# A change to a kernel

A Trainium2 kernel in raw Bass. Each change is traced through the code before it is run; then its result is given, and at the end why.

## The inputs

From the reference program:

~~~python
kernel_name = 'mk_seq_preln_d1_jaxref_r8_dae108'
_drawn_inputs = setup_inputs
def setup_inputs(seed: int=0):
    np.random.seed(seed)
    _w = jnp.asarray
    def _L0_attn_setup():
        import jax, jax.numpy as jnp
        import numpy as np
        HIDDEN = 512
        HEADS = 32
        D_K = HIDDEN // HEADS
        key = jax.random.key(seed)
        ks = jax.random.split(key, 5)
        scale = 1.0 / np.sqrt(HIDDEN)
        x = jax.random.normal(ks[0], (2, 256, HIDDEN), dtype=jnp.float32)
        w_q = jax.random.uniform(ks[1], (HIDDEN, HIDDEN), jnp.float32, -scale, scale)
        w_k = jax.random.uniform(ks[2], (HIDDEN, HIDDEN), jnp.float32, -scale, scale)
        w_v = jax.random.uniform(ks[3], (HIDDEN, HIDDEN), jnp.float32, -scale, scale)
        w_o = jax.random.uniform(ks[4], (HIDDEN, HIDDEN), jnp.float32, -scale, scale)
        return {'x': x, 'w_q': w_q, 'w_k': w_k, 'w_v': w_v, 'w_o': w_o}
    _L0_attn_in = _L0_attn_setup()
    def _L0_ffn_setup():
        import jax, jax.numpy as jnp
        import numpy as np
        H, F, E, K = (512, 800, 8, 2)
        B, S = (1, 64)
        key = jax.random.key(seed)
        k0, k1, k2, k3, k4 = jax.random.split(key, 5)
        x = jax.random.normal(k0, (B, S, H), dtype=jnp.float32)
        gate_w = jax.random.normal(k1, (E, H), dtype=jnp.float32) * 0.02
        w1 = jax.random.normal(k2, (E, F, H), dtype=jnp.float32) * 0.02
        w3 = jax.random.normal(k3, (E, F, H), dtype=jnp.float32) * 0.02
        w2 = jax.random.normal(k4, (E, H, F), dtype=jnp.float32) * 0.02
        return {'x': x, 'gate_w': gate_w, 'w1': w1, 'w2': w2, 'w3': w3}
    _L0_ffn_in = _L0_ffn_setup()
    _d = {'L0_attn_x': _L0_attn_in['x'], 'L0_attn_w_q': _L0_attn_in['w_q'], 'L0_attn_w_k': _L0_attn_in['w_k'], 'L0_attn_w_v': _L0_attn_in['w_v'], 'L0_attn_w_o': _L0_attn_in['w_o'], 'L0_ffn_gate_w': _L0_ffn_in['gate_w'], 'L0_ffn_w1': _L0_ffn_in['w1'], 'L0_ffn_w2': _L0_ffn_in['w2'], 'L0_ffn_w3': _L0_ffn_in['w3']}
    _x0 = _d['L0_attn_x']
    _d['L0_attn_x'] = jax.random.normal(jax.random.fold_in(jax.random.key(seed), 1), (2, 512, 512), dtype=_x0.dtype)
    del _x0
    return _d
def setup_inputs(seed=0):
    import zlib
    import numpy as np
    out = dict(_drawn_inputs(seed))
    spreads = {}
    factors = {'L0_attn_w_q': 5.831,
     'L0_attn_w_k': 4.907,
     'L0_attn_w_v': 3.023,
     'L0_attn_w_o': 3.0,
     'L0_ffn_gate_w': 3.956,
     'L0_ffn_w1': 3.502,
     'L0_ffn_w2': 3.421,
     'L0_ffn_w3': 3.413}
    for name, (base, spread) in spreads.items():
        noise = np.random.default_rng([zlib.crc32(name.encode()), seed]).standard_normal(out[name].shape)
        drawn = base * np.exp(spread * noise) if base else spread * noise
        out[name] = jnp.asarray(drawn.astype(out[name].dtype))
    for name, factor in factors.items():
        out[name] = (out[name] * factor).astype(out[name].dtype)
    return out
~~~

## The kernel

This version passes the check below. Parts that the changes do not touch are left out, as marked.

~~~python
import concourse.bass as bass
from concourse import mybir
from contextlib import ExitStack
P = 128
B, S, HID = 2, 512, 512
NH, D = 32, 16
T = B * S
NT = T // P
TPB = S // P
HC = HID // P
E, F, TOPK = 8, 800, 2
FC = -(-F // P)
FTAIL = F - (FC - 1) * P
STACK = 3 * FTAIL
GH = 4
NG = B * NH // GH
UNITS = 8
PROD = 3
ROWS = PROD * D
HALF = 64
RING = 4
SUBS = 3
CAP_0 = 2 * P
CAP = 302
STEP = 12
CAP_MORE = 2 * P
CAPS = [CAP_0] + [CAP - STEP * n for n in range(E - 1)]
EXTRA = 7
MT = E + EXTRA
THIRDS = sum(c > 2 * P for c in CAPS)
LAST = E - 1
AHEAD = 28
FILL = {57: (0, 0, 2), 58: (0, 2, 3), 59: (0, 3, 4), 60: (1, 0, 1), 61: (1, 1, 2), 62: (1, 2, 3), 63: (1, 3, 4)}
MORE_AT = SUBS * LAST + 2
NSUB = MORE_AT + 2 * EXTRA
UNIT = 2 * HC * P
TUNIT = 2 * HC * FTAIL
NU = FC
LOADS = ((0, 2), (2, 4), (4, NU))
W13 = (FC - 1) * UNIT + TUNIT
PARTS = 3
EPS = 1e-5
def moe_layer(nc: bass.Bass, x, wq, wk, wv, wo, gw, w13, w2, w2t, out):
# ... lines 44 to 46 left out
    ALU, ACT, AX = mybir.AluOpType, mybir.ActivationFunctionType, mybir.AxisListType
    xn2_dram = nc.dram_tensor("xn2_rows", [1 + T, HID], f32, kind="Internal").ap()
    ctx = ExitStack()
    with ctx:
        def sem(name):
            return ctx.enter_context(nc.semaphore(name))
        def sb(c, name, shape, dt=f32):
            return c.enter_context(nc.sbuf_tensor(name, shape, dt))
# ... lines 55 to 66 left out
        sub_of = sb(ctx, "sub_of", [P, NSUB])
        full_at = sb(ctx, "full_at", [P, E, SUBS])
        key_bias = sb(ctx, "key_bias", [P, E])
        cap_bias = sb(ctx, "cap_bias", [P, E])
# ... lines 71 to 78 left out
        q_hi = sb(proj, "q_hi", [P, NT, S], f32r)
        q_lo = sb(proj, "q_lo", [P, NT, S], f32r)
        k_hi = sb(proj, "k_hi", [P, NT, S], f32r)
        k_lo = sb(proj, "k_lo", [P, NT, S], f32r)
        o_all = q_hi[:, :, :].bitcast(f32)
        wo_sb = q_lo[:, 0:HC, :].bitcast(f32)
        w_raw = [t[:, HC:2 * HC, :].bitcast(f32) for t in (q_lo, k_lo, k_hi)]
        att = ExitStack()
        q_shape, k_shape = [P, 4, S], [P, 4, S]
        q0 = sb(att, "q_stack0", q_shape, f32r)
        k0 = sb(att, "k_stack0", k_shape, f32r)
        v_ones = sb(att, "v_ones", [P, NT, NH, D, 2])
        sum_rec = sb(att, "sum_rec", [P, 2, GH * S // P])
        rec_row = sb(att, "rec_row", [P, S])
        pro = ExitStack()
        w_hi, w_lo = zip(*((sb(pro, f"w{n}_hi", [P, HC, HID], f32r), sb(pro, f"w{n}_lo", [P, HC, HID], f32r))
                           for n in "qkv"))
        pro.close()
        q1 = sb(att, "q_stack1", q_shape, f32r)
        k1 = sb(att, "k_stack1", k_shape, f32r)
        q2 = sb(att, "q_stack2", q_shape, f32r)
        k2 = sb(att, "k_stack2", k_shape, f32r)
        q3 = sb(att, "q_stack3", q_shape, f32r)
        k3 = sb(att, "k_stack3", k_shape, f32r)
        qs, ks = (q0, q1, q2, q3), (k0, k1, k2, k3)
        pro = ExitStack()
# ... lines 105 to 107 left out
        pro.close()
        probs_t = sb(att, "probs_t", [P, 2, GH, S])
        o_raw = sb(att, "o_raw", [P, 2, S])
        rec_all = sb(att, "rec_all", [P, S])
        o_norm = sb(att, "o_norm", [P, 2, S])
        att.close()
        proj.close()
        tail = ExitStack()
# ... lines 116 to 197 left out
        ps4 = ctx.enter_context(nc.psum_tensor("ps4", [P, 4, 512], f32))
        ps2 = ctx.enter_context(nc.psum_tensor("ps2", [P, 2, 512], f32))
        ps_o = ctx.enter_context(nc.psum_tensor("ps_o", [P, 512], f32))
        ps_m = ctx.enter_context(nc.psum_tensor("ps_m", [P, 512], f32))
        banks = [ps4[:, i, :] for i in range(4)] + [ps2[:, i, :] for i in range(2)] + [ps_o[:, :], ps_m[:, :]]
        NB = len(banks)
# ... lines 204 to 221 left out
        s_jd = sem("s_jd")
        s_stack = [sem(f"s_stack{r}") for r in range(RING)]
        s_row = [sem(f"s_row{r}") for r in range(4)]
        s_ones = sem("s_ones")
        s_sn = sem("s_sn")
        s_mx = sem("s_mx")
        s_mt = sem("s_mt")
        s_mr = sem("s_mr")
        s_st = sem("s_st")
        s_ex = sem("s_ex")
        s_pv = sem("s_pv")
        s_or = sem("s_or")
        s_so = [sem(f"s_so{r}") for r in range(2)]
        s_rc = sem("s_rc")
        s_rb = sem("s_rb")
        s_sh = sem("s_sh")
        s_on = sem("s_on")
        s_oc = [sem(f"s_oc{r}") for r in range(2)]
        s_zero, s_zt = sem("s_zero"), sem("s_zt")
        s_tail = sem("s_tail")
        s_init = sem("s_init")
        s_rows = sem("s_rows")
        s_rank_0, s_hot_0, s_inv_0 = (sem(n) for n in ("s_rank_0", "s_hot_0", "s_inv_0"))
        s_sorted, s_xt_0, s_xh_0, s_xl_0 = (sem(n) for n in ("s_sorted", "s_xt_0", "s_xh_0", "s_xl_0"))
        s_hot, s_inv, s_where = sem("s_hot"), sem("s_inv"), sem("s_where")
        s_heavy, s_invw, s_weight = sem("s_heavy"), sem("s_invw"), sem("s_weight")
        s_op, s_res, s_xn2, s_t2, s_t2e, s_lg = (sem(n) for n in ("s_op", "s_res", "s_xn2", "s_t2", "s_t2e", "s_lg"))
        s_lsh, s_lex, s_pick, s_rank, s_slot = (sem(n) for n in ("s_lsh", "s_lex", "s_pick", "s_rank", "s_slot"))
# ... lines 250 to 253 left out
        s_lo2 = [sem(f"s_lo2_{h}") for h in range(3)]
        s_xg = [sem(f"s_xg{m}") for m in range(SUBS)]
        s_xt, s_xh, s_xl = (sem(n) for n in ("s_xt", "s_xh", "s_xl"))
        s_ug, s_up, s_silu, s_act = (sem(n) for n in ("s_ug", "s_up", "s_silu", "s_act"))
# ... lines 258 to 260 left out
        s_last = sem("s_last")
        s_add = [sem(f"s_add{m}") for m in range(SUBS)]
        s_now, s_sent = sem("s_now"), sem("s_sent")
        N_CONST = 18
# ... lines 265 to 285 left out
        def job_read(eng, n):
            if jobs[n][0] in "tqk":
                eng.wait_ge(s_jd, d_count[n])
            eng.wait_ge(s_ja, a_count[n])
        def head_at(g, j, rows):
            at, slot, row = (g // 2) % RING, 2 * (g % 2) + j // 2, HALF * (j % 2)
            return [t[at][row:row + rows, slot, :] for t in (qs, ks)]
        def scores_at(u2):
            pair, par = divmod(u2, 2)
            slot, qt = divmod(pair, TPB)
            return 2 * slot + par, qt, par * 2 * TPB + slot * TPB + qt
# ... lines 297 to 311 left out
        def group_done(a, b):
            if a is not None and a % TPB == 1:
                return a // TPB + 1
            return NG - 1 if b == TPB * (NG - 2) + 1 else None
# ... lines 316 to 318 left out
        def tiles_taken(eng):
            eng.wait_ge(s_slot, 1)
            return eng.value_load(more_i[0:1, 0:1], min_val=0, max_val=EXTRA) + E
        def cap_of(i):
            return CAPS[i] if isinstance(i, int) else CAP_MORE
        def subs_of(i):
            return -(-cap_of(i) // P)
        def rows_of_sub(i, m):
            return min(P, cap_of(i) - m * P)
        def thirds(i):
            return sum(subs_of(n) == SUBS for n in range(i)) if isinstance(i, int) else THIRDS
        def subs_ahead(i):
            return 2 * i + thirds(i)
        def sub_at(i):
            return SUBS * i if isinstance(i, int) else 2 * (i - E) + MORE_AT
        def by_rows(i):
            return subs_of(i) == 2
        def rows_tiles(i):
            return sum(by_rows(n) for n in range(i)) if isinstance(i, int) else i - THIRDS
        def downs_done(eng, i):
            if not isinstance(i, int) or i and by_rows(i - 1):
                eng.wait_ge(s_last, 2 * rows_tiles(i))
            elif i:
                eng.wait_ge(s_down, HC * thirds(i))
        def y_bank(i, m):
            return ps2[:, m, :] if by_rows(i) else (ps_o[:, :], ps2[:, 0, :], ps2[:, 1, :])[m]
        def landed(i, m):
            return i if m < 2 else thirds(i)
        def unit_at(u):
            return u * UNIT, UNIT if u < NU - 1 else TUNIT
        def rows_bank(i, m):
            return (ps_m[:, :], ps2[:, 0, :], ps2[:, 1, :])[m] if isinstance(i, int) and i == 0 else (
                ps_m[:, :], ps_o[:, :])[m % 2]
        def max_bank(g, what):
            return max_banks[turn_of[g, what] % 3]
        def max_bank_free(eng, g, what):
            n = turn_of[g, what] - 3
            if n >= 0:
                before, what = turns[n]
                if what in ("maxima", "projection", "router"):
                    eng.wait_ge({"maxima": s_mr, "projection": s_res, "router": s_t2e}[what], before + 1)
                else:
                    eng.wait_ge(s_mx, before * 16 + what + 1)
        lg_banks = (ps_o[:, :], ps4[:, 2, :], ps4[:, 3, :])
        block = ctx.enter_context(nc.Block())
        @block.sync
        def _(sp):
            x_t = x.rearrange("(n p) h -> p n h", p=P)
            for half, done in ((0, s_x[0]), (1, s_x_more)):
                at = slice(half * TPB // 2, (half + 1) * TPB // 2)
                sp.dma_start(x_sb[:, at, :], x_t[:, at, :]).then_inc(done, 16)
            wq_c = wq.rearrange("p (c e) -> p c e", c=HC)
            sp.dma_start(w_raw[0][:, :, 0:P], wq_c[:, :, 0:P]).then_inc(s_wq0, 16)
            sp.dma_start(w_raw[0][:, :, P:HID], wq_c[:, :, P:HID]).then_inc(s_w[0], 16)
            for to, w, done in zip(w_raw[1:], (wk, wv), s_w[1:]):
                sp.dma_start(to, w.rearrange("p (c e) -> p c e", c=HC)).then_inc(done, 16)
            sp.dma_start(x_sb[:, TPB:NT, :], x_t[:, TPB:NT, :]).then_inc(s_x[1], 16)
            sp.wait_ge(s_zero, 3)
            for m in range(SUBS):
                sp.dma_start(out[T + m * P:T + (m + 1) * P, :], rec_row[:, :]).then_inc(s_init, 16)
            sp.dma_start(xn2_dram[0:1, :], rec_row[0:1, :]).then_inc(s_rows, 16)
            def ready(pair):
                if pair != 1:
                    sp.wait_ge(s_ones, min(pair + 1, RING))
                if pair >= RING:
                    sp.wait_ge(s_st, UNITS * (2 * (pair - RING) + 2))
                sp.wait_ge(s_jd, d_count[n_of["k", pair // HC, pair % HC]])
            def stack(pair, pars, kinds):
                at = pair % RING
                for par in pars:
                    for part, (qsrc, ksrc) in enumerate(((q_hi, k_hi), (q_lo, k_hi), (q_hi, k_lo))):
                        dst = slice(HALF * par + D * part, HALF * par + D * (part + 1))
                        for kind in kinds:
                            to, frm = (qs, qsrc) if kind == "q" else (ks, ksrc)
                            sp.dma_start(to[at][dst, :, :].bitcast(f32),
                                         frm[HALF * par:HALF * (par + 1), pair, :].bitcast(f32)).then_inc(s_stack[at], 16)
            for s in range(-4, NG + 2):
                g = s + 1
                if 0 <= g < NG:
                    sp.wait_ge(s_mr, g + 1)
                    for par in range(2):
                        row = HALF * par + ROWS
                        sp.dma_start(qs[(g // 2) % RING][row:row + 1, 2 * (g % 2):2 * (g % 2) + 2, :].bitcast(f32)
                                     .rearrange("a p (t c) -> a (p t) c", c=P),
                                     max_rows[8 * par:8 * par + 8, g % 2, :].bitcast(f32)).then_inc(s_row[g % 4], 16)
                g = s - 2
                if 0 <= g < NG:
                    sp.wait_ge(s_rc, g + 1)
                    if g >= 1:
                        sp.wait_ge(s_sh, g)
                    sp.dma_start(rec_row[1:P:2 * D, :], sum_rec[:, g % 2, :]).then_inc(s_rb, 16)
                g = s - 1
                if 0 <= g < NG:
                    sp.wait_ge(s_or, g + 1)
                    if g >= 2:
                        sp.wait_ge(s_rb, 16 * (g - 1))
                    sp.dma_start(sum_rec[:, g % 2, :], o_raw[1:P:2 * D, g % 2, :]).then_inc(s_so[g % 2], 16)
                if s in (-4, -3) or s >= 2:
                    pair = (s + 4) // 2 if s < 0 else (s + 6) // 2
                    if pair < NG // 2:
                        if s % 2 == 0:
                            ready(pair)
                        stack(pair, [s % 2], "qk")
                elif s == 0:
                    ready(3)
                    stack(3, range(2), "qk")
                elif s == -2:
                    sp.wait_ge(s_ones, 2)
                    ready(1)
                    stack(1, range(2), "q")
# ... lines 429 to 433 left out
                if g >= 0:
                    sp.wait_ge(s_on, g + 1)
                    sp.dma_start(o_all[64 * (g % 2):64 * (g % 2) + 64, g // 2, :],
                                 o_norm[0:P:2, g % 2, :]).then_inc(s_oc[g % 2], 16)
# ... lines 438 to 441 left out
                if s in (NG - 2, NG - 1):
                    b = s - (NG - 2)
                    sp.wait_ge(s_st, UNITS * (NG - 2))
                    sp.dma_start(x1[:, b * TPB:(b + 1) * TPB, :], x_t[:, b * TPB:(b + 1) * TPB, :]).then_inc(s_x[b], 16)
            sp.wait_ge(s_pv, TPB * NG)
            sp.wait_ge(s_on, NG)
            def of_tile(i):
                return (sp.value_load(tile_i[0:1, bass.ds(i, 1)], min_val=0, max_val=E - 1),
                        sp.value_load(new_i[0:1, bass.ds(i, 1)], min_val=0, max_val=1))
            def load13(q, e, cond):
                u0, u1 = LOADS[q]
                at = slice(unit_at(u0)[0], sum(unit_at(u1 - 1)))
                sp.dma_start(w13_sb[:, at], w13[bass.ds(e, 1), :, at].rearrange("a p n -> (a p) n"),
                             cond=cond).then_inc(s_w13[q], 16)
            def load2(e, cond):
                sp.dma_start(w2_sb[:, 0:FC - 1, :].rearrange("p c f -> p (c f)"),
                             w2[bass.ds(e, 1), :, :].rearrange("a p n -> (a p) n"), cond=cond).then_inc(s_w2, 16)
                sp.dma_start(w2_sb[0:STACK, FC - 1, :],
                             w2t[bass.ds(e, 1), :, :].broadcast_to([3, FTAIL, HID]), cond=cond).then_inc(s_w2, 16)
            def ahead(i):
                e, new = of_tile(i)
                for q, (_, u1) in enumerate(LOADS):
                    sp.wait_ge(s_lo13, NU * (i - 1) + u1)
                    load13(q, e, new)
                if isinstance(i, int) and i == 1:
                    for m in range(subs_of(1)):
                        sp.wait_ge(s_xg[m], 16 * (landed(1, m) + 1))
                    sp.dma_start(out[0:T, :].rearrange("(n p) h -> p n h", p=P), x1[:, :, :]).then_inc(s_init, 16)
                for h in range(3):
                    sp.wait_ge(s_lo2[h], i)
                load2(e, new)
            for q in range(len(LOADS)):
                load13(q, 0, None)
            for b in range(B):
                sp.wait_ge(s_xn2, TPB * (b + 1))
                sp.dma_start(xn2_dram[1:1 + T, :].rearrange("(n p) h -> p n h", p=P)[:, b * TPB:(b + 1) * TPB, :],
                             xn2[:, b * TPB:(b + 1) * TPB, :]).then_inc(s_rows, 16)
            for m in range(subs_of(0)):
                sp.wait_ge(s_xg[m], 16)
            sp.wait_ge(s_tail, 1)
            load2(0, None)
            sp.wait_ge(s_slot, 1)
            for i in range(1, E):
                ahead(i)
            n = tiles_taken(sp)
            with sp.Fori(E, MT) as i:
                with sp.If(i < n):
                    ahead(i)
        @block.gpsimd
        def _(pool):
            pool.memset(idle_b[:, :], 1.0).then_inc(s_idle, 1)
            pool.memset(ident[:, :], 0.0).then_inc(s_zero, 1)
            pool.memset(before_b[:, :], 1.0).then_inc(s_zero, 1)
            pool.memset(rec_row[:, :], 0.0).then_inc(s_zero, 1)
            pool.wait_ge(s_zero, 3)
            pool.affine_select(out=ident[:, :], in_=ident[:, :], compare_op=ALU.not_equal, fill=1.0,
                               base=0, pattern=[[-1, P]], channel_multiplier=1).then_inc(s_const, 1)
            pool.affine_select(out=before_b[:, :], in_=before_b[:, :], compare_op=ALU.is_gt, fill=0.0,
                               base=0, pattern=[[1, P]], channel_multiplier=-1).then_inc(s_const, 1)
            pool.memset(ones_b[:, :], 1.0).then_inc(s_const, 1)
            pool.wait_ge(s_xn, TPB)
            pool.memset(v_ones[:, :, :, :, 1], 1.0).then_inc(s_const, 1)
            def prepare(r):
                pool.memset(ks[r][:, :, :].bitcast(f32), 1.0).then_inc(s_ones, 1)
            prepare(0)
            pool.iota(e_of[:, :, :], pattern=[[0, NT], [1, E]], base=0, channel_multiplier=0,
# ... lines 508 to 512 left out
            pool.iota(sub_of[:, :], pattern=[[1, NSUB]], base=0, channel_multiplier=0,
                      allow_small_or_imprecise_dtypes=True).then_inc(s_const, 1)
            pool.iota(full_at[:, :, :], pattern=[[0, E], [CAP_MORE, SUBS]], base=0, channel_multiplier=0,
                      allow_small_or_imprecise_dtypes=True).then_inc(s_const, 1)
            pool.iota(key_bias[:, 1:E], pattern=[[-1, E - 1]], base=E - 1, channel_multiplier=0,
# ... lines 518 to 523 left out
            pool.iota(token_parts[:, 1, :, :], pattern=[[0, TOPK], [0, NT]], base=1, channel_multiplier=1,
                      allow_small_or_imprecise_dtypes=True).then_inc(s_const, 1)
            pool.iota(dump_1[:, 0:SUBS * LAST].rearrange("p (t m) -> p t m", m=SUBS), pattern=[[0, LAST], [P, SUBS]],
                      base=T + 1, channel_multiplier=1, allow_small_or_imprecise_dtypes=True).then_inc(s_const, 1)
            pool.iota(dump_1[:, SUBS * LAST:NSUB].rearrange("p (t m) -> p t m", m=2), pattern=[[0, EXTRA + 1], [P, 2]],
                      base=T + 1, channel_multiplier=1, allow_small_or_imprecise_dtypes=True).then_inc(s_const, 1)
            pool.memset(gw_pad[:, :, :], 0.0).then_inc(s_gz, 1)
            pool.memset(e_before[:, :, :], 1.0).then_inc(s_zt, 1)
            pool.wait_ge(s_zt, 1)
            pool.affine_select(out=e_before[:, :, :], in_=e_before[:, :, :], compare_op=ALU.is_gt, fill=0.0,
                               base=0, pattern=[[1, E], [-1, E]], channel_multiplier=0).then_inc(s_const, 1)
            pool.wait_ge(s_job, n_of["q", 1, HC - 1] + 1)
            prepare(1)
            pool.wait_ge(s_job, n_of["k", 1, HC - 1] + 1)
            prepare(2)
            pool.wait_ge(s_job, len(jobs))
            prepare(3)
            for g in range(NG - 1):
                pool.wait_ge(s_sh, g + 1)
                if g >= 2:
                    pool.wait_ge(s_oc[g % 2], 16 * (g // 2))
                pool.tensor_tensor(o_norm[:, g % 2, :], o_raw[:, g % 2, :], rec_all[:, :],
                                   ALU.mult).then_inc(s_on, 1)
                if g == 10:
                    pool.wait_ge(s_wo, 16)
                    for c in range(HC):
                        pool.tensor_copy(wo_hi[:, c, :], wo_sb[:, c, :]).then_inc(s_woh, 1)
                    for c in range(HC):
                        pool.wait_ge(s_woh, c + 1)
                        pool.tensor_tensor(wo_lo[:, c, :], wo_sb[:, c, :], wo_hi[:, c, :].bitcast(f32),
                                           ALU.subtract).then_inc(s_wol, 1)
                if g % 2 == 1:
# ... lines 556 to 560 left out
                    pool.tensor_tensor(o_lo[:, c, :], o_all[:, c, :], o_hi[:, c, :].bitcast(f32),
                                       ALU.subtract).then_inc(s_ol, 1)
            pool.wait_ge(s_pv, TPB * NG)
            pool.memset(w2_sb[:, FC - 1, :], 0.0).then_inc(s_tail, 1)
            def gather(at, i):
                for m in range(subs_of(i)):
                    rows = rows_of_sub(i, m)
                    pool.indirect_dma_start(
                        out=xg[0:rows, m, :], out_offset=None, in_=xn2_dram[:, :],
                        in_offset=bass.IndirectOffsetOnAxis(ap=at[0:rows, m:m + 1], axis=0)).then_inc(s_xg[m], 16)
            def rows_in(i, count):
                n = subs_of(i)
                pool.tensor_copy(from_now[:, 0:n], from_row[:, bass.ds(sub_at(i), n)]).then_inc(s_now, 1)
                pool.wait_ge(s_now, count)
                pool.tensor_tensor(carrier[:, SUBS:], dump_1[:, 0:1], dump_1[:, 0:1], ALU.add)
                gather(from_now, i)
            def add_rows(i, count):
                n = subs_of(i)
                pool.tensor_copy(to_now[:, 0:n], to_row[:, bass.ds(sub_at(i), n)]).then_inc(s_now, 1)
                pool.wait_ge(s_now, count)
                for m in range(n):
                    rows = rows_of_sub(i, m)
                    pool.wait_ge(s_ye, subs_ahead(i) + m + 1)
                    pool.tensor_tensor(carrier[:, m:m + 1], dump_1[:, 0:1], dump_1[:, 0:1], ALU.add)
                    pool.indirect_dma_start(
                        out=out[:, :], out_offset=bass.IndirectOffsetOnAxis(ap=to_now[0:rows, m:m + 1], axis=0),
                        in_=y_sb[0:rows, m, :], in_offset=None, compute_op=ALU.add).then_inc(s_add[m], 16)
            def added(i):
                for m in range(SUBS):
                    count = landed(i, m)
                    if not (isinstance(count, int) and count == 0):
                        pool.wait_ge(s_add[m], 16 * count)
            pool.wait_ge(s_where, 1)
            pool.wait_ge(s_rows, 16 * (1 + B))
            gather(from_row_0, 0)
            pool.tensor_tensor(carrier[:, SUBS:], dump_1[:, 0:1], dump_1[:, 0:1], ALU.add).then_inc(s_sent, 1)
            pool.wait_ge(s_where, 2)
            pool.wait_ge(s_xt, subs_ahead(1))
            rows_in(1, 1)
            for i in range(E):
# ... lines 601 to 603 left out
                if i == 0:
                    pool.wait_ge(s_where, 3)
                    pool.wait_ge(s_init, 16 * (SUBS + 1))
                added(i)
                add_rows(i, 2 * i + 3 if i < E - 2 else E + i)
# ... lines 609 to 615 left out
        @block.tensor
        def _(pe):
            def three(o, x_hi, x_lo, w_hi, w_lo, start, stop):
                pe.matmul(o, x_hi, w_hi, start=start, stop=False)
                pe.matmul(o, x_hi, w_lo, start=False, stop=False)
                return pe.matmul(o, x_lo, w_hi, start=False, stop=stop)
            def pv(g, kc):
                if not 0 <= g < NG:
                    return
                pe.wait_ge(s_ex, UNITS * g + 2 * (kc + 1))
                if kc == 0 and g >= 1:
                    pe.wait_ge(s_or, g)
                for j in range(GH):
                    last = pe.matmul(ps_o[32 * j:32 * j + 32, :],
                                     v_ones[:, (g // 8) * TPB + kc, (g % 8) * GH + j, :, :].rearrange("p d o -> p (d o)"),
                                     probs_t[:, kc % 2, j, :], start=(kc == 0), stop=(kc == TPB - 1),
                                     tile_position=(0, 32 * j))
                last.then_inc(s_pv, 1)
            def max_t(g):
                pe.wait_ge(s_mx, 16 * (g + 1))
                max_bank_free(pe, g, "maxima")
                pe.transpose(max_bank(g, "maxima")[0:4 * GH, 0:P], neg_max[:, g % 2, :], ident[:, :]).then_inc(s_mt, 1)
            def key_max(g, u2):
                if g >= NG:
                    return
                j, qt, _ = scores_at(u2)
                q, k = head_at(g, j, ROWS)
                max_bank_free(pe, g, u2)
                pe.matmul(max_bank(g, u2), q[:, qt * P:(qt + 1) * P], k, start=True, stop=True).then_inc(s_sn, 1)
            def scores(g, u):
                if not 0 <= g < NG:
                    return
                n = g * UNITS + u
                if n >= 2:
                    pe.wait_ge(s_ex, n - 1)
                kc, half = divmod(u, 2)
                for c in range(2):
                    q, k = head_at(g, 2 * half + c, ROWS + 1)
                    last = pe.matmul(ps4[:, 2 * (n % 2) + c, :], k[:, kc * P:(kc + 1) * P], q, start=True, stop=True)
                last.then_inc(s_st, 1)
            def keep_warm(o, count):
                for _ in range(count):
                    pe.matmul(o[:, 0:2 * P], idle_b[:, 0:P], idle_b[:, :], start=True, stop=True)
# ... lines 659 to 734 left out
            def projection(t, c0, c1):
                if c0 == 0:
                    max_bank_free(pe, t, "projection")
                project(max_bank(t, "projection"), t, c0, c1)
            for a, b in steps:
# ... lines 740 to 743 left out
                if ga < NG and pa == 0 and ga % 2 == 0:
                    pe.wait_ge(s_stack[(ga // 2) % RING], 16 * 12 * (ga // 2 // RING + 1))
                if p == 0 and s < NG:
                    pe.wait_ge(s_row[s % 4], 32 * (s // 4 + 1))
# ... lines 748 to 763 left out
            def turned(t):
                pe.wait_ge(s_xn2, t + 1)
                max_bank_free(pe, t, "router")
                o = max_bank(t, "router")
                for c in range(HC):
                    last = pe.transpose(o[:, c * P:(c + 1) * P], xn2[:, t, c * P:(c + 1) * P], ident[:, :])
                last.then_inc(s_t2, 1)
            def chunk_logits(n, t0, t1):
                pe.wait_ge(s_gw, 16)
                pe.wait_ge(s_t2e, t1)
                pe.wait_ge(s_res, TPB + n + 1)
                o = ps4[:, n, 0:(t1 - t0) * P].rearrange("p (t n) -> p t n", t=t1 - t0)
                for c in range(HC):
                    last = pe.matmul(o[32 * c:32 * c + 32, :, :], gw_pad[:, c, :], xn2T[:, t0:t1, c, :],
                                     start=True, stop=True, tile_position=(0, 32 * c))
                last.then_inc(s_part, 1)
            def summed(n, t0, t1):
                pe.wait_ge(s_sum, 1)
                pe.wait_ge(s_or, NG)
                if n == 1:
                    pe.wait_ge(s_res, TPB + 3)
                pe.wait_ge(s_partc, n + 1)
                for t in range(t0, t1):
                    last = pe.matmul(lg_banks[n][:, t * E:(t + 1) * E], lg_t[:, n, (t - t0) * P:(t - t0 + 1) * P],
                                     chunk_sum[:, :], start=True, stop=True)
                last.then_inc(s_lg, 1)
            def logits(t):
                pe.wait_ge(s_t2e, t + 1)
                pe.wait_ge(s_res, NT)
                for c in range(HC):
                    last = pe.matmul(lg_banks[2][:, t * E:(t + 1) * E], xn2T[:, t, c, :], gw_pad[:, c, 0:E],
                                     start=(c == 0), stop=(c == HC - 1))
                return last
# ... lines 797 to 808 left out
            turned(4)
            pe.wait_ge(s_or, NG)
            keep_warm(ps_o, 4)
            turned(5)
# ... lines 813 to 839 left out
            def slots():
                for k in range(TOPK):
                    pe.wait_ge(s_hot, k + 1)
                    for t in range(NT):
                        last = pe.matmul(ps2[:, 0, 0:NSUB], row_hot[:, k, t, :], token_of[:, k, t, :],
                                         start=(k == 0 and t == 0), stop=(k == TOPK - 1 and t == NT - 1))
                last.then_inc(s_inv, 1)
            def slot_weights():
                for k in range(TOPK):
                    pe.wait_ge(s_heavy, k + 1)
                    for t in range(NT):
                        last = pe.matmul(ps_m[:, 0:PARTS * NSUB], row_hot[:, k, t, :],
                                         weight_of[:, k, t, :, :].rearrange("p a m -> p (a m)"),
                                         start=(k == 0 and t == 0), stop=(k == TOPK - 1 and t == NT - 1))
                last.then_inc(s_invw, 1)
            def rows_in(i, m):
                rows = rows_of_sub(i, m)
                pe.wait_ge(s_xg[m], 16 * (landed(i, m) + 1))
                if not isinstance(i, int):
                    pe.wait_ge(s_ye, subs_ahead(i))
                if not (isinstance(i, int) and i == 0):
                    pe.wait_ge(s_xl, subs_ahead(i) + max(m - 1, 0))
                for c in range(HC):
                    last = pe.transpose(rows_bank(i, m)[:, c * P:c * P + rows], xg[0:rows, m, c * P:(c + 1) * P],
                                        ident[0:rows, 0:rows])
                last.then_inc(s_xt, 1)
# ... lines 866 to 907 left out
            def rows_out(i):
                pe.wait_ge(s_yt, HC * (thirds(i) + 1))
                for m in range(subs_of(i)):
                    rows = rows_of_sub(i, m)
                    for h in range(HC):
                        last = pe.transpose(y_bank(i, m)[0:rows, h * P:(h + 1) * P], yT[:, h, m * P:m * P + rows],
                                            ident[:, :])
                    last.then_inc(s_yr, 1)
# ... lines 916 to 936 left out
            def down_tail(i, h, cap):
                pe.matmul(ps2[:, h % 2, 0:cap], w2_hi[0:STACK, FC - 1, h * P:(h + 1) * P], act_hi[0:STACK, FC - 1, 0:cap],
                          start=False, stop=True).then_inc(s_down, 1)
# ... lines 940 to 991 left out
        def _(a):
            def root(n, t0, t1):
                a.wait_ge(s_var, n)
                a.activation(rstd[:, t0:t1], rstd[:, t0:t1], ACT.Sqrt).then_inc(s_std, 1)
            def weights(which):
                a.wait_ge(s_w[which], 16)
                at = slice(P if which == 0 else 0, HID)
                a.activation(w_hi[which][:, :, at], w_raw[which][:, :, at], ACT.Copy).then_inc(s_wh, 1)
            def maxima(g):
                a.wait_ge(s_mt, g + 1)
                if g >= 2:
                    a.wait_ge(s_row[(g - 2) % 4], 32 * ((g - 2) // 4 + 1))
                a.activation(max_rows[:, g % 2, :], max_bank(g, "maxima")[0:4 * GH, 0:P], ACT.Copy).then_inc(s_mr, 1)
            root(1, 0, 2)
            a.wait_ge(s_wq0, 16)
# ... lines 1007 to 1022 left out
                                 ACT.Copy).then_inc(s_ja, 1)
                else:
                    hi = q_hi if kind == "q" else k_hi
                    a.activation(hi[:, b * HC + i, :], o, ACT.Copy).then_inc(s_ja, 1)
                if n >= nj and (1, 2) in between[n - nj]:
                    maxima(0)
            for at, b in steps:
                s, p = divmod(b, TPB)
                if p == 1 and s >= 1:
                    g = s - 1
                    a.wait_ge(s_pv, TPB * (g + 1))
                    if g >= 2:
                        a.wait_ge(s_so[g % 2], 16 * (g // 2))
                        a.wait_ge(s_on, g - 1)
                    a.activation(o_raw[:, g % 2, :], ps_o[:, :], ACT.Copy).then_inc(s_or, 1)
                if group_done(at, b) is not None:
                    maxima(group_done(at, b))
                for u in (2 * p, 2 * p + 1):
                    if s < NG:
                        n = s * UNITS + u
                        kc, half = divmod(u, 2)
                        m = s * TPB + kc
                        if m >= 2 and half == 0:
                            a.wait_ge(s_pv, m - 1)
                        a.wait_ge(s_st, n + 1)
                        a.activation(probs_t[:, kc % 2, 2 * half:2 * half + 2, :], ps4[:, 2 * (n % 2):2 * (n % 2) + 2, :],
                                     ACT.Exp, scale=D ** -0.5).then_inc(s_ex, 1)
            def turned(t):
                a.wait_ge(s_t2, t + 1)
                a.activation(xn2T[:, t, :, :], max_bank(t, "router").rearrange("p (c t) -> p c t", c=HC),
                             ACT.Copy).then_inc(s_t2e, 1)
            def parts_out(n, tiles):
                a.wait_ge(s_part, n + 1)
                a.activation(lg_t[:, n, 0:tiles * P], ps4[:, n, 0:tiles * P], ACT.Copy).then_inc(s_partc, 1)
# ... lines 1057 to 1087 left out
            def split2(i, h):
                a.wait_ge(s_w2, 32 * (i + 1))
                downs_done(a, i)
                c = slice(FC // 2, FC) if h else slice(0, FC // 2)
                a.activation(w2_hi[:, c, :], w2_sb[:, c, :], ACT.Copy).then_inc(s_hi2, 1)
# ... lines 1093 to 1110 left out
            def inner_hi(i, u, cap):
                a.wait_ge(s_act, NU * i + u + 1)
                downs_done(a, i)
                if u < NU - 1:
                    a.activation(act_hi[:, u, 0:cap], act[:, u % 2, 0:cap], ACT.Copy).then_inc(s_ah, 1)
                else:
                    at = slice(FTAIL, 2 * FTAIL)
                    a.activation(act_hi[0:FTAIL, u, 0:cap], act[at, u % 2, 0:cap], ACT.Copy)
                    a.activation(act_hi[at, u, 0:cap], act[at, u % 2, 0:cap], ACT.Copy).then_inc(s_ah, 1)
            def rows_hi(i, m):
                a.wait_ge(s_xt, subs_ahead(i) + m + 1)
                if not (isinstance(i, int) and i == 0):
                    a.wait_ge(s_up, NU * i)
                rows = rows_of_sub(i, m)
                a.activation(xgT_hi[:, :, m * P:m * P + rows],
                             rows_bank(i, m).rearrange("p (c t) -> p c t", c=HC)[:, :, 0:rows],
                             ACT.Copy).then_inc(s_xh, 1)
            def hidden_out(i, h):
                a.wait_ge(s_down, HC * thirds(i) + h + 1)
                if thirds(i) == 0:
                    a.wait_ge(s_init, 16 * (SUBS + 1))
                else:
                    a.wait_ge(s_yr, SUBS * thirds(i))
                cap = cap_of(i)
                a.activation(yT[:, h, 0:cap], ps2[:, h % 2, 0:cap], ACT.Copy).then_inc(s_yt, 1)
            def y_out(i, m):
                if by_rows(i):
                    a.wait_ge(s_last, 2 * rows_tiles(i) + m + 1)
                else:
                    a.wait_ge(s_yr, SUBS * thirds(i) + m + 1)
                a.wait_ge(s_weight, 1)
                free = landed(i, m)
# ... lines 1143 to 1196 left out
        def _(v):
            chain, norms = [0], [0]
            def link(ins):
                chain[0] += 1
                ins.then_inc(s_dve, 1)
                v.wait_ge(s_dve, chain[0])
            def spread(x, t0, t1):
                for t in range(t0, t1):
                    ins = v.bn_stats(stats[:, t, :], x[:, t, :])
                link(ins)
            def variance(t0, t1):
                for t in range(t0, t1):
                    ins = v.bn_aggr(aggr[:, t, :], stats[:, t, :])
                link(ins)
                v.tensor_scalar(rstd[:, t0:t1], aggr[:, t0:t1, 1], EPS, None, ALU.add).then_inc(s_var, 1)
            def scaled(to, x, t0, t1, done):
                norms[0] += 1
                v.wait_ge(s_std, norms[0])
                link(v.reciprocal(rstd[:, t0:t1], rstd[:, t0:t1]))
                for t in range(t0, t1):
                    v.tensor_scalar(to[:, t, :], x[:, t, :], aggr[:, t, 0:1], rstd[:, t:t + 1],
                                    ALU.subtract, ALU.mult).then_inc(done, 1)
            def weights(which):
                v.wait_ge(s_wh, which + 1)
                at = slice(P if which == 0 else 0, HID)
                v.tensor_tensor(w_lo[which][:, :, at], w_raw[which][:, :, at], w_hi[which][:, :, at].bitcast(f32),
                                ALU.subtract).then_inc(s_wl, 1)
            def maximum(g, u2):
                _, _, col = scores_at(u2)
                v.wait_ge(s_sn, g * 16 + u2 + 1)
                v.tensor_reduce(neg_max[:, g % 2, col:col + 1], max_bank(g, u2), AX.X, ALU.max,
                                negate=True).then_inc(s_mx, 1)
# ... lines 1229 to 1239 left out
            for n, (kind, b, i) in enumerate(jobs):
# ... lines 1241 to 1258 left out
                if n >= nj:
                    for g, u2 in between[n - nj]:
                        maximum(g, u2)
            def residual(t):
                v.wait_ge(s_x[t // TPB], 32)
                v.wait_ge(s_op, t + 1)
                o = max_bank(t, "projection") if t < TPB else ps4[:, t % TPB, :]
                v.tensor_tensor(x1[:, t, :], o, x1[:, t, :], ALU.add).then_inc(s_res, 1)
            def spread_x1(t0, t1):
                v.wait_ge(s_res, t1)
                spread(x1, t0, t1)
                variance(t0, t1)
            for s in range(0, NG + 2):
                ga = s + 2
                if ga < NG:
                    v.wait_ge(s_mt, ga - 1)
                for u2 in range(16):
                    if ga < NG:
                        maximum(ga, u2)
                    g = s - 2
                    if u2 == 1 and g >= 0:
                        v.wait_ge(s_so[g % 2], 16 * (g // 2 + 1))
                        v.reciprocal(sum_rec[:, g % 2, :], sum_rec[:, g % 2, :]).then_inc(s_rc, 1)
                        if s == NG - 1:
                            residual(0)
                            v.tensor_reduce(chunk_sum[:, :], ident[:, :].rearrange("p (c k) -> p c k", c=HC)[:, :, 0:E]
                                            .rearrange("p c e -> p e c"), AX.X, ALU.max).then_inc(s_sum, 1)
                        elif s == NG:
                            residual(1)
                            spread_x1(0, 2)
                        elif s == NG + 1:
                            scaled(xn2, x1, 0, 2, s_xn2)
                            residual(2)
                    if u2 == 11 and g >= 0:
                        v.wait_ge(s_rb, 16 * (g + 1))
                        if g >= 1:
                            v.wait_ge(s_on, g)
                        v.stream_shuffle(rec_all[:, :], rec_row[:, :], [1] * 32).then_inc(s_sh, 1)
            v.wait_ge(s_sh, NG)
            v.wait_ge(s_oc[(NG - 1) % 2], 16 * (NG // 2 - 1))
            v.tensor_tensor(o_norm[:, (NG - 1) % 2, :], o_raw[:, (NG - 1) % 2, :], rec_all[:, :],
                            ALU.mult).then_inc(s_on, 1)
            spread_x1(2, 3)
            residual(3)
            scaled(xn2, x1, 2, 3, s_xn2)
            spread_x1(3, 4)
            v.wait_ge(s_endh, 1)
            v.tensor_tensor(o_lo[:, NG // 2 - 1, :], o_all[:, NG // 2 - 1, :], o_hi[:, NG // 2 - 1, :].bitcast(f32),
                            ALU.subtract).then_inc(s_endl, 1)
            scaled(xn2, x1, 3, 4, s_xn2)
            for t in range(TPB, NT):
# ... lines 1310 to 1401 left out
            def subs_hot():
                subs = sub_of[:, :].unsqueeze(1).broadcast_to([P, NT, NSUB])
                for k in range(TOPK):
                    ins = v.tensor_tensor(sub_hot[:, k, :, :], subs,
                                          slot_sub[:, k, :].unsqueeze(2).broadcast_to([P, NT, NSUB]), ALU.is_equal)
                link(ins)
            def tokens_of(k):
                v.tensor_tensor(token_of[:, k, :, :], sub_hot[:, k, :, :],
                                tokens[:, k, :].unsqueeze(2).broadcast_to([P, NT, NSUB]), ALU.mult)
            def rows_of(k):
                v.tensor_tensor(row_hot[:, k, :, :], row_of[:, :].unsqueeze(1).broadcast_to([P, NT, P]),
                                slot_row[:, k, :].unsqueeze(2).broadcast_to([P, NT, P]), ALU.is_equal).then_inc(s_hot, 1)
            def tables():
                v.wait_ge(s_inv, 1)
                v.tensor_copy(from_row[:, :], ps2[:, 0, 0:NSUB]).then_inc(s_where, 1)
                link(v.tensor_copy(inv[:, 0, :], ps2[:, 0, 0:NSUB]))
                link(v.scalar_tensor_tensor(empty[:, :], inv[:, 0, :], 0.0, dump_1[:, :], ALU.is_equal, ALU.mult))
                v.scalar_tensor_tensor(to_row[:, :], inv[:, 0, :], -1.0, empty[:, :],
                                       ALU.add, ALU.add).then_inc(s_where, 1)
            def token_weights():
                v.wait_ge(s_lex, 1)
                link(v.tensor_scalar(wrec[:, :], second[:, :], 1.0, None, ALU.add))
                link(v.reciprocal(wtok[:, 0, :], wrec[:, :]))
                link(v.tensor_tensor(wtok[:, 1, :], wtok[:, 0, :], second[:, :], ALU.mult))
                link(v.tensor_copy(parts[:, 0, :, :], wtok[:, :, :]))
                link(v.tensor_tensor(w_rest[:, 0, :, :], wtok[:, :, :], parts[:, 0, :, :], ALU.subtract))
                link(v.tensor_copy(parts[:, 1, :, :], w_rest[:, 0, :, :]))
                link(v.tensor_tensor(w_rest[:, 1, :, :], w_rest[:, 0, :, :], parts[:, 1, :, :], ALU.subtract))
                link(v.tensor_copy(parts[:, 2, :, :], w_rest[:, 1, :, :]))
            def weights_of(k):
                for n in range(PARTS):
                    ins = v.tensor_tensor(weight_of[:, k, :, n, :], sub_hot[:, k, :, :],
                                          parts[:, n, k, :].unsqueeze(2).broadcast_to([P, NT, NSUB]), ALU.mult)
                ins.then_inc(s_heavy, 1)
            def weights_in():
                v.wait_ge(s_invw, 1)
                link(v.tensor_copy(weight_parts[:, :, :].rearrange("p a m -> p (a m)"), ps_m[:, 0:PARTS * NSUB]))
                link(v.tensor_tensor(inv[:, 1, :], weight_parts[:, 0, :], weight_parts[:, 1, :], ALU.add))
                v.tensor_tensor(inv[:, 1, :], inv[:, 1, :], weight_parts[:, 2, :], ALU.add).then_inc(s_weight, 1)
            def split2(i, h):
                v.wait_ge(s_hi2, 2 * i + h + 1)
                downs_done(v, i)
                c = slice(FC // 2, FC - 1) if h else slice(0, FC // 2)
                v.tensor_tensor(w2_lo[:, c, :], w2_sb[:, c, :], w2_hi[:, c, :].bitcast(f32),
                                ALU.subtract).then_inc(s_lo2[h], 1)
                if h:
                    at = slice(FTAIL, 2 * FTAIL)
                    v.tensor_tensor(w2_hi[at, FC - 1, :], w2_sb[at, FC - 1, :], w2_hi[at, FC - 1, :].bitcast(f32),
                                    ALU.subtract).then_inc(s_lo2[2], 1)
            def rows_lo(i, m):
                v.wait_ge(s_xh, subs_ahead(i) + m + 1)
                if not (isinstance(i, int) and i == 0):
                    v.wait_ge(s_up, NU * i)
                rows = rows_of_sub(i, m)
                at = slice(m * P, m * P + rows)
                v.tensor_tensor(xgT_lo[:, :, at], rows_bank(i, m).rearrange("p (c t) -> p c t", c=HC)[:, :, 0:rows],
                                xgT_hi[:, :, at].bitcast(f32), ALU.subtract).then_inc(s_xl, 1)
# ... lines 1459 to 1477 left out
            def inner_lo(i, u, cap):
                v.wait_ge(s_ah, NU * i + u + 1)
                downs_done(v, i)
                if u < NU - 1:
                    v.tensor_tensor(act_lo[:, u, 0:cap], act[:, u % 2, 0:cap], act_hi[:, u, 0:cap].bitcast(f32),
                                    ALU.subtract).then_inc(s_al, 1)
                else:
                    at = slice(FTAIL, 2 * FTAIL)
                    v.tensor_tensor(act_hi[2 * FTAIL:STACK, u, 0:cap], act[at, u % 2, 0:cap], act_hi[at, u, 0:cap].bitcast(f32),
                                    ALU.subtract).then_inc(s_al, 1)
# ... lines 1488 to 1542 left out
def kernel(L0_attn_x, L0_attn_w_q, L0_attn_w_k, L0_attn_w_v, L0_attn_w_o,
# ... lines 1544 to 1547 left out
    def rows_first(w_t):
        r, n = w_t.shape
        return np.ascontiguousarray(w_t.reshape(r // P, P, n).transpose(1, 0, 2).reshape(P, -1))
# ... lines 1551 to 1573 left out
    args = [nc.dram_tensor(k, a.shape, mybir.dt.from_np(a.dtype), kind="ExternalInput").ap() for k, a in arrays.items()]
    args.append(nc.dram_tensor("out", (T + SUBS * P, HID), mybir.dt.float32, kind="ExternalOutput").ap())
# ... lines 1576 to 1579 left out
~~~

## The check

Each version is built for the chip and then run in the instruction-level simulator with its race detector on. The run must end, and the outputs must be finite and agree with the reference within bounds. A version can fail by a data race, a semaphore race, a deadlock, NaN or inf, wrong values, a read of memory that it has not written, or a refusal by the build. The simulator fills memory that was never written with NaN and refuses most reads of bytes that still belong to an earlier tile. The race detector takes semaphore waits and drains, with what follows from them, as order. Queue order serves between TensorE's matmuls and transposes, except in the row-tile case below; on another engine it does not order a compute instruction's write after an earlier compute instruction's read, whatever the distance. It also counts as data races, when nothing orders them, two engines on one PSUM bank and 32-partition quadrant, reads included; two matmuls from different row tiles of one tiling mode into one bank and quadrant; and two Pool instructions in which different Q7 cores both read or both write the same 16 partitions, the cores being counted from each operand's start partition. A wait on an engine's compute instruction covers its earlier compute instructions. Most reads of SBUF or PSUM bytes last written under another tensor's name are refused, padding included.

## Change 1, to the kernel above

~~~diff
--- before.py
+++ after.py
@@ -88,8 +88,7 @@
         q0 = sb(att, "q_stack0", q_shape, f32r)
         k0 = sb(att, "k_stack0", k_shape, f32r)
         v_ones = sb(att, "v_ones", [P, NT, NH, D, 2])
-        sum_rec = sb(att, "sum_rec", [P, 2, GH * S // P])
-        rec_row = sb(att, "rec_row", [P, S])
+        rec_ps = sb(att, "rec_ps", [P, S])
         pro = ExitStack()
         w_hi, w_lo = zip(*((sb(pro, f"w{n}_hi", [P, HC, HID], f32r), sb(pro, f"w{n}_lo", [P, HC, HID], f32r))
                            for n in "qkv"))
@@ -231,10 +230,8 @@
         s_ex = sem("s_ex")
         s_pv = sem("s_pv")
         s_or = sem("s_or")
-        s_so = [sem(f"s_so{r}") for r in range(2)]
         s_rc = sem("s_rc")
-        s_rb = sem("s_rb")
-        s_sh = sem("s_sh")
+        s_wide = sem("s_wide")
         s_on = sem("s_on")
         s_oc = [sem(f"s_oc{r}") for r in range(2)]
         s_zero, s_zt = sem("s_zero"), sem("s_zt")
@@ -375,8 +372,8 @@
             sp.dma_start(x_sb[:, TPB:NT, :], x_t[:, TPB:NT, :]).then_inc(s_x[1], 16)
             sp.wait_ge(s_zero, 3)
             for m in range(SUBS):
-                sp.dma_start(out[T + m * P:T + (m + 1) * P, :], rec_row[:, :]).then_inc(s_init, 16)
-            sp.dma_start(xn2_dram[0:1, :], rec_row[0:1, :]).then_inc(s_rows, 16)
+                sp.dma_start(out[T + m * P:T + (m + 1) * P, :], rec_ps[:, :]).then_inc(s_init, 16)
+            sp.dma_start(xn2_dram[0:1, :], rec_ps[0:1, :]).then_inc(s_rows, 16)
             def ready(pair):
                 if pair != 1:
                     sp.wait_ge(s_ones, min(pair + 1, RING))
@@ -401,18 +398,14 @@
                         sp.dma_start(qs[(g // 2) % RING][row:row + 1, 2 * (g % 2):2 * (g % 2) + 2, :].bitcast(f32)
                                      .rearrange("a p (t c) -> a (p t) c", c=P),
                                      max_rows[8 * par:8 * par + 8, g % 2, :].bitcast(f32)).then_inc(s_row[g % 4], 16)
-                g = s - 2
+                g = s - 1
                 if 0 <= g < NG:
                     sp.wait_ge(s_rc, g + 1)
-                    if g >= 1:
-                        sp.wait_ge(s_sh, g)
-                    sp.dma_start(rec_row[1:P:2 * D, :], sum_rec[:, g % 2, :]).then_inc(s_rb, 16)
-                g = s - 1
-                if 0 <= g < NG:
-                    sp.wait_ge(s_or, g + 1)
-                    if g >= 2:
-                        sp.wait_ge(s_rb, 16 * (g - 1))
-                    sp.dma_start(sum_rec[:, g % 2, :], o_raw[1:P:2 * D, g % 2, :]).then_inc(s_so[g % 2], 16)
+                    if g == 0:
+                        sp.wait_ge(s_ones, RING + 1)
+                    else:
+                        sp.wait_ge(s_on, g)
+                    sp.dma_start(rec_all[0:P:2, :], rec_ps[1:P:2, :]).then_inc(s_wide, 16)
                 if s in (-4, -3) or s >= 2:
                     pair = (s + 4) // 2 if s < 0 else (s + 6) // 2
                     if pair < NG // 2:
@@ -492,7 +485,7 @@
             pool.memset(idle_b[:, :], 1.0).then_inc(s_idle, 1)
             pool.memset(ident[:, :], 0.0).then_inc(s_zero, 1)
             pool.memset(before_b[:, :], 1.0).then_inc(s_zero, 1)
-            pool.memset(rec_row[:, :], 0.0).then_inc(s_zero, 1)
+            pool.memset(rec_ps[:, :], 0.0).then_inc(s_zero, 1)
             pool.wait_ge(s_zero, 3)
             pool.affine_select(out=ident[:, :], in_=ident[:, :], compare_op=ALU.not_equal, fill=1.0,
                                base=0, pattern=[[-1, P]], channel_multiplier=1).then_inc(s_const, 1)
@@ -538,8 +531,10 @@
             prepare(2)
             pool.wait_ge(s_job, len(jobs))
             prepare(3)
+            pool.memset(rec_all[:, :], 1.0).then_inc(s_ones, 1)
             for g in range(NG - 1):
-                pool.wait_ge(s_sh, g + 1)
+                pool.wait_ge(s_or, g + 1)
+                pool.wait_ge(s_wide, 16 * (g + 1))
                 if g >= 2:
                     pool.wait_ge(s_oc[g % 2], 16 * (g // 2))
                 pool.tensor_tensor(o_norm[:, g % 2, :], o_raw[:, g % 2, :], rec_all[:, :],
@@ -625,6 +620,7 @@
                 pe.wait_ge(s_ex, UNITS * g + 2 * (kc + 1))
                 if kc == 0 and g >= 1:
                     pe.wait_ge(s_or, g)
+                    pe.wait_ge(s_rc, g)
                 for j in range(GH):
                     last = pe.matmul(ps_o[32 * j:32 * j + 32, :],
                                      v_ones[:, (g // 8) * TPB + kc, (g % 8) * GH + j, :, :].rearrange("p d o -> p (d o)"),
@@ -1032,7 +1028,6 @@
                     g = s - 1
                     a.wait_ge(s_pv, TPB * (g + 1))
                     if g >= 2:
-                        a.wait_ge(s_so[g % 2], 16 * (g // 2))
                         a.wait_ge(s_on, g - 1)
                     a.activation(o_raw[:, g % 2, :], ps_o[:, :], ACT.Copy).then_inc(s_or, 1)
                 if group_done(at, b) is not None:
@@ -1277,8 +1272,6 @@
                         maximum(ga, u2)
                     g = s - 2
                     if u2 == 1 and g >= 0:
-                        v.wait_ge(s_so[g % 2], 16 * (g // 2 + 1))
-                        v.reciprocal(sum_rec[:, g % 2, :], sum_rec[:, g % 2, :]).then_inc(s_rc, 1)
                         if s == NG - 1:
                             residual(0)
                             v.tensor_reduce(chunk_sum[:, :], ident[:, :].rearrange("p (c k) -> p c k", c=HC)[:, :, 0:E]
@@ -1289,12 +1282,17 @@
                         elif s == NG + 1:
                             scaled(xn2, x1, 0, 2, s_xn2)
                             residual(2)
-                    if u2 == 11 and g >= 0:
-                        v.wait_ge(s_rb, 16 * (g + 1))
+                    g = s - 1
+                    if u2 == 7 and 0 <= g < NG:
+                        v.wait_ge(s_pv, TPB * (g + 1))
                         if g >= 1:
-                            v.wait_ge(s_on, g)
-                        v.stream_shuffle(rec_all[:, :], rec_row[:, :], [1] * 32).then_inc(s_sh, 1)
-            v.wait_ge(s_sh, NG)
+                            v.wait_ge(s_wide, 16 * g)
+                        else:
+                            v.wait_ge(s_init, 16 * SUBS)
+                            v.wait_ge(s_rows, 16)
+                        v.reciprocal(rec_ps[:, :], ps_o[:, :]).then_inc(s_rc, 1)
+            v.wait_ge(s_or, NG)
+            v.wait_ge(s_wide, 16 * NG)
             v.wait_ge(s_oc[(NG - 1) % 2], 16 * (NG // 2 - 1))
             v.tensor_tensor(o_norm[:, (NG - 1) % 2, :], o_raw[:, (NG - 1) % 2, :], rec_all[:, :],
                             ALU.mult).then_inc(s_on, 1)
~~~

### Trace

1. The diff, hunk by hunk.
 - SBUF: `sum_rec` [P,2,16] and `rec_row` [P,512] go; `rec_ps` [P,512] comes.
 - Semaphores: `s_so`, `s_rb`, `s_sh` go; `s_wide` comes.
 - SP prologue: the zero DMAs read `rec_ps`.
 - SP loop: two small DMAs per group become one, `rec_all[0:P:2, :]` from `rec_ps[1:P:2, :]`, at g = s - 1.
 - Pool: zero memset of `rec_ps`; memset of `rec_all` to 1.0 with a fifth `s_ones`; the o_norm loop waits `s_or` and `s_wide`.
 - PE: `pv(g, 0)` also waits `s_rc >= g`.
 - ScalarE: the copy of `ps_o` loses its `s_so` wait.
 - VectorE: the old reciprocal and `stream_shuffle` go; at u2 == 7 there is `reciprocal(rec_ps, ps_o)`; the last multiply waits `s_or`, `s_wide`.

2. Space and names. `sum_rec` frees 2·16·4 = 128 bytes per partition and `rec_row` is replaced by the same 2048 bytes, so space shrinks. `rec_ps` is fully written by Pool's memset before SP reads it behind `sp.wait_ge(s_zero, 3)`. `rec_all` is memset whole after `pool.wait_ge(s_job, len(jobs))`, and SP's first write to its even rows waits `s_ones >= RING + 1` = 5. Odd rows keep 1.0. Every byte Pool reads is written under its own name.

3. Is the arithmetic the same? `pv` puts GH = 4 heads on 32 partitions each, with d, o interleaved; o = 1 is the column of ones, so odd partitions hold sums. `rec_ps` odd rows hold 1/sum, and the DMA puts row 2k+1 on row 2k, the row of value d = k. The product on even rows is value/sum, and `o_norm[0:P:2]` is what leaves. Reciprocals of the even (value) rows are never used. Values hold.

4. Write hazards on `rec_ps` and `rec_all`. For g = 0 the reciprocal waits `s_init, 16 * SUBS` = 48 and `s_rows, 16`, so the zero DMAs are done. The other `s_init` DMA comes in `ahead(1)`, after the attention phase, and the later `s_rows` ones follow `s_xn2`, so neither count is met early. For g >= 1 it waits `s_wide, 16 * g`, the DMA that read the previous contents. SP's overwrite of `rec_all` waits `s_on >= g`, Pool's previous multiply. One `s_wide` DMA is in flight at a time, since DMA g+1 needs `s_rc >= g+2`, which needs `s_wide >= 16(g+1)`. Closed.

5. The removed waits. ScalarE's `s_so[g % 2]` protected `o_raw` from a DMA read that no longer exists; `s_on >= g - 1` still orders the multiply of g-2 before the overwrite. Pool now takes `s_or >= g+1` itself, so its read of `o_raw` is ordered. The last VectorE multiply waits `s_or, NG` and `s_wide, 16 * NG`; closed as well.

6. `ps_o` reuse by PE. `pv(g, 0)` with g >= 1 waits both `s_or >= g` and `s_rc >= g`, so both readers have finished before the bank is overwritten. After the attention loop, `keep_warm(ps_o, 4)` waits `s_or, NG`, without `s_rc`; whether an earlier unseen wait or the `s_xn2` waits in `turned` cover it is checked: `turned(4)` waits `s_xn2 >= 5`, whose VectorE instruction comes after the last reciprocal in queue order, and a wait on an engine's compute instruction covers its earlier compute instructions. That closes.

7. Can `s_rc` deadlock PE? The reciprocal for g sits after `maximum(g + 3, 7)`, which needs `key_max(g + 3, 7)` from PE. If PE issued `pv(g+1, 0)` ahead of that, they would wait on each other. The relevant part of the `steps` body is left out, so this order cannot be decided.

8. Both ScalarE and VectorE now read `ps_o`. Is there an order between the two reads? ScalarE: `a.wait_ge(s_pv, TPB * (g + 1))`, then `a.activation(o_raw[:, g % 2, :], ps_o[:, :], ACT.Copy).then_inc(s_or, 1)`. VectorE: `v.wait_ge(s_pv, TPB * (g + 1))`, `v.wait_ge(s_wide, 16 * g)`, then `v.reciprocal(rec_ps[:, :], ps_o[:, :])`. Neither waits on the other's `s_or` or `s_rc` for this g. The Trainium skill's PSUM page says that two engines on one bank and quadrant collide, ScalarE read against VectorE read included.

9. Could the maxima order them in a middle trip? At s = 10, g = 9: VectorE first did `maximum(12, 7)`. On ScalarE the `maxima` call follows the `o_raw` copy in the loop body, and a `key_max` three turns after a "maxima" turn waits `s_mr`. With `a` near `b`, that chain could carry copy(9) → `s_mr` → PE → `s_sn` → VectorE. The turns are left out, so middle trips may be ordered.

10. The end trips. NG = 2·32/4 = 16. At s = 14, ga = 16, so `if ga < NG` is false: no `s_mt` wait and no `maximum` runs. The u2 == 1 block has g = 12 and s is neither 15, 16 nor 17, so it does nothing. At u2 == 7, g = 13: the only waits are `s_pv >= 56` and `s_wide >= 208`. VectorE's previous work is `maximum(15, 15)` from s = 13.

11. Does either wait carry copy(13)? `s_pv = 56` is `pv(13, 3)`, which the copy itself waits for, so it precedes the copy. `s_wide = 208` completes the DMA for g = 12, issued by SP at s = 13 after `s_mr >= 15` (maxima(14), ScalarE at a = 53, in group 13's part), `s_rc >= 13`, `s_on >= 12`. Pool's twelfth multiply needs `s_or >= 12`, copy(11). None of these needs `s_or = 14`, copy(13). And `maximum(15, 15)` rests on `key_max(15, 15)`, whose bank turns wait on `s_mx` or on maxima(14), again not copy(13); maxima(15) sits after copy(13) at b = 57, but it needs `max_t(15)`, which needs `maximum(15, 15)` to be finished, so it is after that instruction.

12. In the other direction, copy(13) waits `s_pv >= 56` and `s_on >= 12`, never `s_rc >= 14`. Both engines are released by the same `pv(13, 3)` increment. All 128 partitions of bank `ps_o` are read by both, unordered. The same lack of a direct wait holds at s = 16 for g = 15.

13. Forecast: values, space and buffer reuse come out sound, and a deadlock over `pv` and `key_max` stays undecided. The firm finding is the unordered pair of reads of `ps_o` by ScalarE and VectorE, certain for g = 13 and possibly earlier. The race detector should report a PSUM bank conflict.

Verdict before the run: it fails with a data race (chance of passing: 8 in 100).

### Result

The version failed with a data race.

~~~text
PsumBankConflict: PSUM bank conflict (core 0): DVE READ(ps_o) and the earlier Activation READ(ps_o) both use PSUM bank 6, partitions 0-31, and nothing orders them: the earlier instruction is Activation instruction #52 and engine DVE is only synchronized with Activation instructions through #50.
Prior Instruction I-6118 : ACT Activation wait:S[s_pv]>=4 out=[dt.float32@o_raw_set:[[1024, 128], [1, 512]]] in=[dt.float32@ps_o_set:[[512, 128], [1, 512]], 0, 1, 0] func=ActivationFunctionType.Copy  update:S[s_or]++1
Current Instruction I-7699 : DVE Reciprocal wait:S[s_rows]>=16 out=[dt.float32@rec_ps_set:[[512, 128], [1, 512]]] in=[dt.float32@ps_o_set:[[512, 128], [1, 512]]]  update:S[s_rc]++1
~~~

## Trying a fix

Step 8 found it. The message shows it already at g = 0: the copy with `s_pv >= 4` is Activation #52, while the reciprocal on DVE is ordered only after #50; both read bank 6. VectorE must wait for that group's `s_or`, which also implies `s_pv`.

~~~diff
--- before.py
+++ after.py
@@ -1285,5 +1285,5 @@
                     g = s - 1
                     if u2 == 7 and 0 <= g < NG:
-                        v.wait_ge(s_pv, TPB * (g + 1))
+                        v.wait_ge(s_or, g + 1)
                         if g >= 1:
                             v.wait_ge(s_wide, 16 * g)
~~~

`s_or >= g + 1` puts the copy of group g before its reciprocal in all 16 groups, and the copy follows `pv(g, 3)`. The copy needs only `s_on >= g - 1`, not this reciprocal. Reaching the reciprocal at g = 0 suggests that `key_max(3, 7)` precedes `pv(1, 0)`. Remaining risks are left-out step order, the early memset of `rec_all` over reused space, and shifted addresses. Chance of passing: 76 in 100.

The patched version deadlocked.

~~~text
DeadlockException: Deadlock detected!
simulate(): machine quiescent with 27 timeline(s) still parked — deadlock:
  Core 0: DVE waits for PE, PE waits for DVE.
  The program has branches, so an instruction said to be still to come may never run.
  Core 0: DVE is stuck at I-7910 (TensorReduce, kernel.py:1222): s_sn (Sem141) is 150 and must be >= 151. PE I-2630 (Matmult, kernel.py:640) would add 1, but comes 4 instructions after I-2625, where PE is
~~~

### A second try, on top of the first

The run shows no bank conflict now; a deadlock that the race hid has surfaced, the one step 7 left open. Value 151 of `s_sn` is `9 * 16 + 6 + 1`: DVE stands at `maximum(9, 6)`, at s = 7, ahead of the reciprocal of g = 6 at `u2 == 7`. PE stands four instructions before that `key_max`, likely at the first of the four matmuls of `pv(7, 0)`, whose added `s_rc >= 7` needs this reciprocal. The change's line `if u2 == 7 and 0 <= g < NG:` sets it off. The reciprocals of g = 0 to 5 passed there; the steps likely shift their interleaving near group 9. With PE's order and its `s_rc` wait kept, the repair must run the reciprocal before `maximum(g + 3, 6)` from g = 6 on. Dropping PE's wait instead would let `pv` overwrite `ps_o` unread.

~~~diff
--- before.py
+++ after.py
@@ -1284,5 +1284,5 @@
                             residual(2)
                     g = s - 1
-                    if u2 == 7 and 0 <= g < NG:
+                    if u2 == (7 if g < 6 else 4) and 0 <= g < NG:
                         v.wait_ge(s_or, g + 1)
                         if g >= 1:
~~~

At g = 6 `s_sn` had reached 150, so `key_max(9, 5)` precedes PE's stop. After `maximum(9, 4)` the reciprocal needs only the copy of group 6 and the previous DMA, both of which rest on earlier PE work, and it then frees `pv(7, 0)`. Groups 0 to 5 keep the place that ran. The risks are a further shift of the left-out steps and unseen reuse of the space under `rec_all` and the tail. Chance of passing: 70 in 100.

The patched version passed the check.

The pass confirms both orders: each group's copy of `ps_o` before its reciprocal, and no deadlock with the split place. The patched version was not run on a chip. It cures the race and gives up the side-by-side reads. "The copy needs only `s_on >= g - 1`" is false: it also waits `s_pv`, and `s_on` only for g >= 2. "VectorE must wait for that group's `s_or`" is too strict: a ScalarE wait for that group's `s_rc` before the copy would also order the two reads, though it was not tried. "must run the reciprocal before `maximum(g + 3, 6)`" was shown at g = 6 alone; for later groups that bound and the place 4 rest on left-out `steps`, and 4 was not tested against other places.

## Why change 1 failed

Two engines may not use one PSUM bank and quadrant unordered, reads included: the check states it, and the Trainium skill's PSUM page agrees. Before the change the copy was the attention loop's only reader of `ps_o`; VectorE took its sums from `sum_rec` in SBUF.

The second rule is that in-order engines deadlock when each stands before the instruction that the other awaits. The reciprocal has to come ahead of any `maximum` whose `key_max` PE issues after the `pv` that waits for that reciprocal. Before the change `pv(g, 0)` had no `s_rc` wait, so it did not depend on the reciprocal of group g - 1.

A chip would be harmed if the reads overlapped: the PSUM page measured ScalarE read with VectorE read raising `PSUM_COLLISION`, mostly with wrong data.

The trace in hindsight. The forecast was right about the race. Step 8 decided it: it sets both engines' waits side by side and finds neither waiting on `s_or` or `s_rc` for the same g.

Steps 9 to 12 sought the certain case at the end trips and settled on g = 13, leaving earlier groups possible; the run shows the conflict already at g = 0. Recounts hold: NG = 16, 56 = 4·14, 208 = 16·13. Steps 9 and 11 lean on left-out lines, the order of `turns` and of PE's work in `steps`, and no message names the g = 13 pair.

Step 7 left a deadlock undecided. With the race gone the first try met one around group 6, likely the one that step describes. The patched version keeps the `s_rc` wait in `pv` and passes with the reciprocal placed earlier from g = 6 on.

To carry over. When a change gives a PSUM bank a second reading engine, check that the two readers are ordered wherever they use the same quadrant, by a wait of one on the other or by a chain of waits through other engines, starting with the first trip: a shared wait on the producer, here `s_pv`, releases both at once. Then check that the producer's new wait on the second reader closes no circle in any trip, since the interleaving of the engines' work may shift along the loop.
